# A change to a kernel

A Trainium2 kernel in raw Bass. Each change is traced through the code before it is run; then its result is given, and at the end why.

## The inputs

From the reference program:

~~~python
kernel_name = 'mk_perceiver_d1_seqx_r8_4116b9'
~~~

The reference program's inputs, by name, type and shape:

~~~text
x: float32 [4, 128, 128]
ctx_1024: float32 [4, 2048, 128]
mask_BxS2_bf1: bool [4, 2048]
L0_xattn_ln1_s: float32 [128]
L0_xattn_ln1_b: float32 [128]
L0_xattn_lnc_s: float32 [128]
L0_xattn_lnc_b: float32 [128]
L0_xattn_Wq: float32 [128, 1024]
L0_xattn_Wkv: float32 [128, 2048]
L0_xattn_null_kv: float32 [2, 64]
L0_xattn_Wo: float32 [1024, 128]
L0_xattn_lno_s: float32 [128]
L0_xattn_lno_b: float32 [128]
L0_attn_Wq: float32 [128, 128]
L0_attn_bq: float32 [128]
L0_attn_Wk: float32 [128, 128]
L0_attn_bk: float32 [128]
L0_attn_Wv: float32 [128, 128]
L0_attn_bv: float32 [128]
L0_attn_Wo: float32 [128, 128]
L0_attn_norm_w: float32 [8]
L0_ffn_ln_g: float32 [128]
L0_ffn_ln_b: float32 [128]
L0_ffn_attn_w: float32 [128, 128]
L0_ffn_attn_b: float32 [128]
L0_ffn_gate_w: float32 [128, 8]
L0_ffn_w1: float32 [8, 128, 512]
L0_ffn_b1: float32 [8, 512]
L0_ffn_w2: float32 [8, 512, 128]
L0_ffn_b2: float32 [8, 128]
L0_ffn_next_w: float32 [128, 128]
L0_ffn_next_b: float32 [128]
~~~

## The kernel

This version passes the check below. Parts that the changes do not touch are left out, as marked.

~~~python
from contextlib import ExitStack
import numpy as np
import concourse.bass as bass
from concourse import mybir
ALU = mybir.AluOpType
ACT = mybir.ActivationFunctionType
AX_X = mybir.AxisListType.X
F32 = mybir.dt.float32
F16 = mybir.dt.float16
U8 = mybir.dt.uint8
P = 128
B = 4
NCTX = 2048
JT = NCTX // P
NT = B * JT
H, DH = 16, 64
HT = H * DH // P
GH = 8
NG = B * H // GH
GW = GH * P
# ... lines 21 to 26 stand in the diff
E, FF = 8, 512
FT = FF // P
# ... lines 29 to 34 left out
R_BQKV, R_NEXTB, R_LNOS, R_LNOB, R_NW = 0, 3 * P, 4 * P, 5 * P, 6 * P
NROW = R_NW + D2
M_AW, M_NEXT, M_ATTN = 0, 4, 5
def build(nc, x, ctx_in, mask, Wq, Wkv, Wo, w1, w2, vectors, spread, squares, rope, out):
    with ExitStack() as ctx:
        def sb(name, shape, dt=F32):
            return ctx.enter_context(nc.sbuf_tensor(name, shape, dt))
        sems = {}
        def S(name):
            if name not in sems:
                sems[name] = ctx.enter_context(nc.semaphore(name))
            return sems[name]
        cx = sb("cx", [P, NT, P])
        ch = sb("ch", [P, NT, P], F16)
# ... lines 49 to 58 left out
        wvo = sb("wvo", [P, H, P + 1])
# ... lines 60 to 65 left out
        osum = cx[:, :, :].rearrange("p t d -> p (t d)")
# ... lines 67 to 82 left out
        xb = x_sb
# ... lines 84 to 86 left out
        ident = sb("ident", [P, P])
# ... lines 88 to 90 left out
        awT = sb("awT", [P, 4 * P])
        rowb = sb("rowb", [P, NROW])
        bqkv, nextb = rowb[:, R_BQKV:R_NEXTB], rowb[:, R_NEXTB:R_LNOS]
        lnos, lnob, nw = rowb[:, R_LNOS:R_LNOB], rowb[:, R_LNOB:R_NW], rowb[:, R_NW:NROW]
        late_w = sb("late_w", [P, 2, P])
        nextw, attnw = late_w[:, 0, :], late_w[:, 1, :]
        wm = sb("wm", [P, 3])
        rp = sb("rp", [P, 2 * D2])
        cosw = sb("cosw", [P, D2])
        sinw = sb("sinw", [P, D2])
        eps = sb("eps", [P, 5])
# ... lines 102 to 105 left out
        c0 = sb("c0", [P, P])
        stats = sb("stats", [P, JT, 6])
        stats2 = sb("stats2", [P, B, 6])
        mv = sb("mv", [P, JT, 2])
        mv2 = sb("mv2", [P, B, 2])
        sd = sb("sd", [P, JT])
        sd2 = sb("sd2", [P, B])
        rs = sb("rs", [P, JT])
        rs2 = sb("rs2", [P, B])
        sd3 = sb("sd3", [P, B])
        rs3 = sb("rs3", [P, B])
# ... lines 117 to 123 stand in the diff
        mall = sb("mall", [P, NHEADS], F16)
        pnull = sb("pnull", [P, NHEADS])
        ps = ctx.enter_context(nc.psum_tensor("ps", [P, 8, 512], F32))
        psf = ps[:, :, :].rearrange("p a n -> p (a n)")
        SC = [psf[:, 0:GW], psf[:, GW:2 * GW]]
# ... lines 129 to 165 stand in the diff
        hgh = arena[2][:, 0:1024].bitcast(F16)
        hgl = arena[2][:, 1024:2048].bitcast(F16)
        hb = ql[:, :].bitcast(F32)[:, 0:2048]
        hg = ql[:, :].bitcast(F32)[:, 2048:4096]
        yT = arena[0][:, 0:512]
# ... lines 171 to 176 stand in the diff
            return cols.rearrange("p (j o n) -> p o j n", o=2, n=P)
        UNITS = 2 * AHEAD
        QP = H // 2
# ... lines 180 to 191 left out
        T, V, A, G = nc.tensor, nc.vector, nc.scalar, nc.gpsimd
        @block.sync
        def _(sp):
# ... lines 195 to 217 left out
            sp.dma_start(late_w[:, :, :], squares[M_NEXT:M_ATTN + 1].rearrange("k p n -> p k n")).then_inc(S("late_in"), 16)
            sp.dma_start(rp[:, :], rope).then_inc(S("late_in"), 16)
            for b in range(1, B):
                sp.wait_ge(S("c_split"), b)
                rotate(b)
            sp.wait_ge(S("g_mm"), QP)
            sp.wait_ge(S("wvo_mm"), 2)
            sp.wait_ge(S("c0_mm"), 1)
            for k in range(4):
                if k:
                    sp.wait_ge(S("w_split"), k)
                if k < 2:
                    sp.dma_start(w_stage.rearrange("p (e f) -> p e f", e=4),
                                 w1[4 * k:4 * k + 4].rearrange("e d f -> d e f")).then_inc(S("w_in"), 16)
# ... lines 232 to 237 stand in the diff
            sp.wait_ge(S("stored"), 16)
        @block.gpsimd
        def _(gp):
            n = [0]
            def step(ins):
                n[0] += 1
                ins.then_inc(S("gp_step"), 1)
                gp.wait_ge(S("gp_step"), n[0])
# ... lines 246 to 276 left out
            for b in range(1, B):
# ... lines 278 to 282 left out
                gp.wait_ge(S(f"ctx_in{b}"), 16)
# ... lines 284 to 290 left out
                step(G.tensor_scalar(negmu, gp_sum[:, :, 0], -1.0 / P, 0.0, op0=ALU.mult, op1=ALU.add))
                step(G.tensor_tensor(xt, xt, negmu.unsqueeze(2).to_broadcast([P, JT, P]), ALU.add))
                step(G.tensor_tensor(gp_sq, xt, xt, ALU.mult))
# ... lines 294 to 300 stand in the diff
                step(G.tensor_tensor(clt, xt, cht, ALU.subtract))
                step(G.memset(clt[:, :, 0:1], 0.0))
                G.tensor_copy(cht[:, :, 0:1], mt_b.unsqueeze(2)).then_inc(S("c_split"), 1)
            gp.wait_ge(S("c_split"), B - 1)
            gp.wait_ge(S("g_mm"), QP)
            gp.wait_ge(S("wvo_mm"), 2)
            gp.wait_ge(S("c0_mm"), 1)
            for k in range(4):
                gp.wait_ge(S("w_in"), 16 * (k + 1))
                half = slice(4 * (k % 2), 4 * (k % 2) + 4)
                hi, lo = ((w1h, w1l) if k < 2 else (w2h, w2l))
                hi, lo = (w[:, half].rearrange("p e t n -> p (e t n)") for w in (hi, lo))
# ... lines 313 to 340 stand in the diff
            act.dma_start(wq, Wq).then_inc(S("wq_in"), 16)
            act.dma_start(wkv, Wkv).then_inc(S("wkv_in"), 16)
            act.dma_start(wo, Wo.rearrange("(t p) n -> p t n", p=P)).then_inc(S("wo_in"), 16)
            def root(name, dst, src, e, scale=1.0):
                act.wait_ge(S(name + "_var"), 1)
                A.activation(dst, src, ACT.Sqrt, bias=eps[:, e:e + 1], scale=scale).then_inc(S(name + "_sd"), 1)
            root("x", sd2[:, :], mv2[:, :, 1], 3, 1.0 + 1e-6)
            act.wait_ge(S("wqT_mm"), 1)
            A.activation(wqT, OB.rearrange("p (t n) -> p t n", t=HT), ACT.Copy).then_inc(S("wqT_ready"), 1)
            act.wait_ge(S("xnT_mm"), 1)
            A.activation(xnT, ps[:, 6, :], ACT.Identity, bias=col[:, V_LN1B:V_LN1B + 1],
                         scale=col[:, V_LN1S:V_LN1S + 1]).then_inc(S("xnT_ready"), 1)
            act.wait_ge(S("wkT_mm"), 1)
            A.activation(wkT.rearrange("p t d -> p (t d)"), SC[0], ACT.Copy, scale=QSCALE).then_inc(S("wkT_raw"), 1)
# ... lines 355 to 377 left out
            for what, k in opening:
# ... lines 379 to 384 left out
                elif what == "C":
                    act.wait_ge(S("c0_mm"), 1)
                    A.activation(c0[:, :], ps[:, 0, 0:P], ACT.Copy).then_inc(S("c0_ready"), 1)
                    A.activation(awT[:, :], ps[:, 1, :], ACT.Copy).then_inc(S("c0_ready"), 1)
                elif k % 2 and k >= 3:
                    row_to_slot(k // 2 - 1)
            def exps(s2, pr, with_row=False):
                act.wait_ge(S("qk"), pr * 2 + (s2 + 1))
                if not (isinstance(pr, int) and pr == 0):
                    act.wait_ge(S("pl_ready"), pr * 2 + (s2 - 1))
                A.activation(p32[:, s2, :], SC[s2], ACT.Exp).then_inc(S("p32_ready"), 1)
                if with_row:
                    row_to_slot(pr + (AHEAD - 1))
                if not (isinstance(pr, int) and pr == 0):
                    act.wait_ge(S("av"), pr * 2 + (s2 - 1))
# ... lines 400 to 447 stand in the diff
            for c in range(4):
                act.wait_ge(S("hb_ready"), c + 1)
                for dst in (hgh, hg):
                    A.activation(dst[:, c * 512:(c + 1) * 512], hb[:, c * 512:(c + 1) * 512], ACT.Gelu).then_inc(S("hg_ready"), 1)
            act.wait_ge(S("fo_ready"), 1)
            A.activation(fg, fo, ACT.Gelu).then_inc(S("fg_ready"), 1)
        @block.vector
        def _(dve):
            n = [0]
            def step(ins):
                n[0] += 1
                ins.then_inc(S("dve_step"), 1)
            def settle():
                dve.wait_ge(S("dve_step"), n[0])
# ... lines 462 to 472 stand in the diff
            def one_over(dst, src, name):
# ... lines 474 to 484 stand in the diff
            settle()
# ... lines 486 to 495 left out
            V.tensor_scalar(lmat[:, 1:P], dmat[:, 1:P], V_col(col, V_LNCS), None, op0=ALU.mult).then_inc(S("lmat"), 1)
            dve.wait_ge(S("mask_mm"), 1)
            V.tensor_copy(mcol[:, :], ps[:, 7, 0:NT]).then_inc(S("mask_col"), 1)
# ... lines 499 to 541 left out
                V.tensor_reduce(mx[:, m, half:half + 1], src, op=ALU.max, axis=AX_X, negate=True).then_inc(S("max_read"), 1)
            def head_max(h, m=0):
# ... lines 544 to 546 left out
                V.scalar_tensor_tensor(out=mall[:, bass.ds(h, 1)], in0=mt[:, :], scalar=SHIFT,
                                       in1=nneg[:, bass.ds(h, 1)], op0=ALU.add, op1=ALU.min).then_inc(S("m_ready"), 1)
# ... lines 549 to 554 left out
            V.tensor_tensor(xb[:, :, :], x_sb[:, :, :], lnob.unsqueeze(1).to_broadcast([P, B, P]),
                            ALU.add).then_inc(S("xb_ready"), 1)
            dve.sem_inc(S("sums_ready"), 1)
# ... lines 558 to 685 stand in the diff
            dve.wait_ge(S("z_mm"), 8)
            done(V.tensor_copy(zT, ps[:, 6, :]), "zT_ready")
# ... lines 688 to 728 left out
        def _(pe):
            def mm(o, a, b_, start=True, stop=True, **k):
                return T.matmul(o, a, b_, start=start, stop=stop, **k)
# ... lines 732 to 820 left out
            def qk(s2, pr):
                first = isinstance(pr, int) and pr == 0
# ... lines 823 to 832 left out
            def av(s2, pr, start=False, stop=False):
                pe.wait_ge(S("pl_ready"), pr * 2 + (s2 + 1))
                if start:
                    pe.wait_ge(S("sums_ready"), (pr >> 3) + 1)
# ... lines 837 to 844 left out
            def head_unit(pr, half):
                h = pr + AHEAD
                pe.wait_ge(S("max_read"), h * 2 + half)
# ... lines 848 to 864 stand in the diff
                pair(p1, p1 - 1, start=True)
                with pe.Fori(2, 8) as p:
                    pr = g * 8 + p
                    pair(pr, pr - 1)
                p8 = g * 8 + 8
# ... lines 870 to 914 stand in the diff
                b = hb_ // 2
# ... lines 916 to 937 stand in the diff
                        vcol = b * 512 + (q4 * 4 + j) * 32
# ... lines 939 to 950 stand in the diff
            for b in range(B):
                last = mm(ps[:, 0, b * P:(b + 1) * P], zT[:, b * P:(b + 1) * P], awT[:, 3 * P:4 * P])
# ... lines 953 to 991 left out
def _layout(inputs):
    def get(name):
        return np.ascontiguousarray(inputs[name])
# ... lines 995 to 1023 left out
~~~

## The check

Each version is built for the chip and then run in the instruction-level simulator with its race detector on. The run must end, and the outputs must be finite and agree with the reference within bounds. A version can fail by a data race, a semaphore race, a deadlock, NaN or inf, wrong values, a read of memory that it has not written, or a refusal by the build. The simulator fills memory that was never written with NaN and refuses most reads of bytes that still belong to an earlier tile. The race detector takes semaphore waits and drains, with what follows from them, as order. Queue order serves between TensorE's matmuls and transposes, except in the row-tile case below; on another engine it does not order a compute instruction's write after an earlier compute instruction's read, whatever the distance. It also counts as data races, when nothing orders them, two engines on one PSUM bank and 32-partition quadrant, reads included; two matmuls from different row tiles of one tiling mode into one bank and quadrant; and two Pool instructions in which different Q7 cores both read or both write the same 16 partitions, the cores being counted from each operand's start partition. A wait on an engine's compute instruction covers its earlier compute instructions. Most reads of SBUF or PSUM bytes last written under another tensor's name are refused, padding included.

## Change 1, to the kernel above

~~~diff
--- before.py
+++ after.py
@@ -21,6 +21,7 @@
 NHEADS = B * H
 PAIRS = NG * JT // 2
 AHEAD = 9
+LATE = NHEADS - AHEAD
 SHIFT = 60000.0
 QSCALE = H ** -0.5
 H2, D2 = 16, 8
@@ -117,7 +118,7 @@
         rmask = sb("rmask", [P, JT])
         nmr = sb("nmr", [P, JT])
         gp_col = sb("gp_col", [P, 4, JT])
-        mhalf = sb("mhalf", [P, JT])
+        mhalf = sb("mhalf", [P, DH])
         nneg = sb("nneg", [P, NHEADS])
         mx = sb("mx", [P, 2, 2])
         mt = sb("mt", [P, 1])
@@ -129,37 +130,33 @@
         OB = psf[:, 2 * GW:3 * GW]
         MB = psf[:, 3 * GW:4 * GW]
         arena = [t[:, :, :].rearrange("p t d -> p (t d)").bitcast(F32) for t in (ch, cl, cTh, cTl)]
-        zs = [arena[0][:, 0:2048], arena[0][:, 2048:4096], arena[2][:, 0:2048], arena[2][:, 2048:4096]]
-        zs = [t.rearrange("p (h n) -> p h n", h=H) for t in zs]
-        y_part = arena[3][:, 3456:3584]
-        y3 = arena[1][:, 0:512].rearrange("p (b n) -> p b n", b=B)
-        yh = arena[1][:, 512:1024].rearrange("p (b n) -> p b n", b=B)
-        x1 = arena[1][:, 1024:1536].rearrange("p (b n) -> p b n", b=B)
-        u = arena[1][:, 1536:2048].rearrange("p (b n) -> p b n", b=B)
-        x1u = arena[1][:, 2048:2560].rearrange("p (b n) -> p b n", b=B)
-        uT = arena[1][:, 2560:3072]
-        ident16 = arena[1][:, 3072:3072 + P // 2].bitcast(F16)
-        zT = arena[1][:, 3584:4096]
-        qk = arena[2][:, 0:1024]
-        val = arena[2][:, 1024:1536]
-        qk_sq = arena[2][:, 1536:2560]
-        cross = arena[2][:, 2560:3584]
-        qk3 = qk.rearrange("p (m d) -> p m d", d=D2)
-        cross3 = cross.rearrange("p (m d) -> p m d", d=D2)
+        zs = [a_[:, 0:2048].rearrange("p (h n) -> p h n", h=H) for a_ in (arena[0], arena[2])]
+        y3 = arena[0][:, 2048:2560].rearrange("p (b n) -> p b n", b=B)
+        yh = arena[0][:, 2560:3072].rearrange("p (b n) -> p b n", b=B)
+        x1 = arena[1][:, 0:512].rearrange("p (b n) -> p b n", b=B)
+        u = arena[1][:, 512:1024].rearrange("p (b n) -> p b n", b=B)
+        x1u = arena[1][:, 1024:1536].rearrange("p (b n) -> p b n", b=B)
+        uT = arena[1][:, 1536:2048]
+        ident16 = arena[1][:, 2048:2048 + P // 2].bitcast(F16)
+        zT = arena[1][:, 2112:2624]
+        y_part = arena[1][:, 2624:2752]
+        den = arena[1][:, 2752:2816]
+        rden = arena[1][:, 2816:2880]
+        qk = arena[2][:, 2048:3072]
         vz = arena[3][:, 0:2048]
+        cross = arena[3][:, 2048:2560]
+        qk_sq = arena[3][:, 2560:3072]
+        val = osum[:, 0:512]
+        qk_r = osum[:, 512:1536]
+        rms = osum[:, 1536:1664]
         lateh = ql[:, :].rearrange("p (a n) -> p a n", a=2)
         st = lateh[:, 0, :].rearrange("p (b s h c) -> p b s h c", b=B, s=2, h=H2)
         stT = lateh[:, 1, :].rearrange("p (b s g n) -> p b s g n", b=B, s=2, g=4)
-        qk_r = arena[3][:, 2048:3072]
-        rms = arena[3][:, 3072:3200]
-        rinv = arena[3][:, 3200:3328]
-        den = arena[3][:, 3328:3392]
-        rden = arena[3][:, 3392:3456]
         patt = qh[:, :].bitcast(F32).rearrange("p (s n) -> p s n", s=4)
         w3 = arena[1][:, 0:512].rearrange("p (b n) -> p b n", b=B)
         wh = arena[1][:, 512:1024].rearrange("p (b n) -> p b n", b=B)
-        x2 = arena[1][:, 1536:2048].rearrange("p (b n) -> p b n", b=B)
-        wnT = arena[1][:, 2560:3072]
+        x2 = arena[1][:, 3072:3584].rearrange("p (b n) -> p b n", b=B)
+        wnT = arena[1][:, 3584:4096]
         xaT = arena[0][:, 2048:2560]
         xah = arena[0][:, 2560:2816].bitcast(F16)
         xal = arena[0][:, 2816:3072].bitcast(F16)
@@ -171,6 +168,7 @@
         fo = arena[0][:, 512:1024].rearrange("p (b n) -> p b n", b=B)
         fg = arena[0][:, 1024:1536].rearrange("p (b n) -> p b n", b=B)
         fin = arena[0][:, 1536:2048].rearrange("p (b n) -> p b n", b=B)
+        ST_BANK = [4, 5, 5, 7]
         def by_parity(banks):
             return banks.rearrange("p (o j n) -> p o j n", o=2, n=P)
         def head_order(cols):
@@ -232,6 +230,12 @@
                 else:
                     sp.dma_start(w_stage.rearrange("p (a n) -> p a n", n=P),
                                  w2[4 * k - 8:4 * k - 4].rearrange("e (t p) n -> p (e t) n", p=P)).then_inc(S("w_in"), 16)
+            for n, (h0, h1) in enumerate(((0, 48), (48, 56))):
+                sp.wait_ge(S("sums_ready"), h1 // GH + 1)
+                if n:
+                    sp.wait_ge(S("den_in"), 16 * h0)
+                with sp.Fori(h0, h1) as h:
+                    sp.dma_start(den[:, bass.ds(h, 1)], osum[0:1, bass.ds(h * P, P)]).then_inc(S("den_in"), 16)
             o3 = out.rearrange("b t d -> t b d")
             sp.wait_ge(S("fin"), 1)
             sp.dma_start(o3, fin).then_inc(S("stored"), 16)
@@ -294,7 +298,7 @@
                 step(G.tensor_tensor(gp_sum, gp_sq[:, :, 0:DH], gp_sq[:, :, DH:P], ALU.add))
                 fold(gp_sum)
                 step(G.tensor_scalar(gp_col[:, 1, :], gp_sum[:, :, 0], 1.0 / P, 1e-6, op0=ALU.mult, op1=ALU.add))
-                step(G.tensor_tensor(gp_col[:, 2, :], gp_col[:, 1, :], mhalf[:, :], ALU.pow))
+                step(G.tensor_tensor(gp_col[:, 2, :], gp_col[:, 1, :], mhalf[:, 0:JT], ALU.pow))
                 step(G.tensor_tensor(gp_col[:, 3, :], gp_col[:, 2, :], mt_b, ALU.mult))
                 step(G.tensor_tensor(xt, xt, gp_col[:, 3, :].unsqueeze(2).to_broadcast([P, JT, P]), ALU.mult))
                 step(G.tensor_copy(cht, xt))
@@ -313,28 +317,59 @@
                 step(G.tensor_scalar(w_stage, w_stage, WSCALE, 0.0, op0=ALU.mult, op1=ALU.add))
                 step(G.tensor_copy(hi, w_stage))
                 G.tensor_tensor(lo, w_stage, hi, ALU.subtract).then_inc(S("w_split"), 1)
-            gp.wait_ge(S("sums_ready"), NG + 1)
+            gp.wait_ge(S("sums_ready"), 7)
             G.memset(vz, 0.0).then_inc(S("vz_clear"), 1)
-            gp.wait_ge(S("max_read"), 2 * NHEADS)
             G.memset(lateh[:, 0, :].bitcast(F32), 0.0).then_inc(S("st_clear"), 1)
             G.tensor_copy(ident16, ident[:, :]).then_inc(S("ident16"), 1)
-            for b in range(B // 2):
-                gp.wait_ge(S("zs_dve"), 2 * b + 2)
-                gp.wait_ge(S("zs_act"), 2 * b + 2)
-                for w in (8, 4, 2):
-                    step(G.tensor_tensor(zs[b][:, 0:w], zs[b][:, 0:w], zs[b][:, w:2 * w], ALU.add))
-                G.tensor_tensor(y3[:, b, :], zs[b][:, 0], zs[b][:, 1], ALU.add).then_inc(S("y_gp"), 1)
-            gp.wait_ge(S("rope_ready"), 1)
-            gp.wait_ge(S("qkv_ready"), 1)
-            G.tensor_tensor(cross3[:, :, 0::2], qk3[:, :, 1::2], sinw[:, 0::2].unsqueeze(1).to_broadcast([P, P, 4]),
-                            ALU.mult).then_inc(S("cross"), 1)
-            G.tensor_tensor(cross3[:, :, 1::2], qk3[:, :, 0::2], sinw[:, 1::2].unsqueeze(1).to_broadcast([P, P, 4]),
-                            ALU.mult).then_inc(S("cross"), 1)
-            for hb_ in range(1, 8, 2):
+            def sum_heads(n, b, heads, first):
+                gp.wait_ge(S("zs_read"), n)
+                w = heads // 2
+                while w > 1:
+                    step(G.tensor_tensor(zs[b % 2][:, first:first + w], zs[b % 2][:, first:first + w],
+                                         zs[b % 2][:, first + w:first + 2 * w], ALU.add))
+                    w //= 2
+                step(G.tensor_tensor(y3[:, b, :], zs[b % 2][:, first], zs[b % 2][:, first + 1], ALU.add))
+                G.tensor_tensor(y3[:, b, :], y3[:, b, :], c0[:, :], ALU.add).then_inc(S("y_gp"), 1)
+            def rsqrt(name, s_, dst, src, scale, e, w):
+                gp.wait_ge(S(name + "_var"), s_ + 1)
+                step(G.tensor_scalar(dst, src, scale, e, op0=ALU.mult, op1=ALU.add))
+                G.tensor_tensor(dst, dst, mhalf[:, 0:w], ALU.pow).then_inc(S(name + "_rs"), 1)
+            def norm_rs(name, s_, e):
+                rsqrt(name, s_, rs2[:, 2 * s_:2 * s_ + 2], mv2[:, 2 * s_:2 * s_ + 2, 1], 1.0, e, 2)
+            def cross_part(s_):
+                gp.wait_ge(S("rope_ready"), 1)
+                gp.wait_ge(S("qkv_ready"), s_ + 1)
+                c3 = cross.rearrange("p (m d) -> p m d", d=D2)
+                q3 = qk[:, s_ * 512:(s_ + 1) * 512].rearrange("p (m d) -> p m d", d=D2)
+                for k in range(2):
+                    G.tensor_tensor(c3[:, :, k::2], q3[:, :, 1 - k::2],
+                                    sinw[:, k::2].unsqueeze(1).to_broadcast([P, DH, 4]), ALU.mult).then_inc(S("cross"), 1)
+            def rms_rs(s_):
+                v = rms[:, s_ * DH:(s_ + 1) * DH]
+                rsqrt("rms", s_, v, v, 1.0 / D2, float(np.finfo(np.float32).eps), DH)
+            def causal_cut(hb_):
                 gp.wait_ge(S("squared"), hb_ + 1)
                 pv = patt[:, hb_ % 4, :].rearrange("p (h q) -> p h q", h=GH)
                 G.affine_select(out=pv, in_=pv, compare_op=ALU.is_ge, fill=0.0, base=0,
                                 pattern=[[0, GH], [1, P]], channel_multiplier=-1).then_inc(S("cut_gp"), 1)
+            sum_heads(4, 0, H, 0)
+            sum_heads(8, 1, H, 0)
+            norm_rs("y", 0, 1e-6)
+            norm_rs("x1", 0, 1e-5)
+            sum_heads(12, 2, H, 0)
+            sum_heads(14, 3, GH, 0)
+            cross_part(0)
+            rms_rs(0)
+            norm_rs("y", 1, 1e-6)
+            causal_cut(0)
+            norm_rs("x1", 1, 1e-5)
+            causal_cut(1)
+            causal_cut(2)
+            cross_part(1)
+            rms_rs(1)
+            causal_cut(3)
+            causal_cut(5)
+            causal_cut(7)
         @block.scalar
         def _(act):
             act.dma_start(x_sb[:, :, :], x.rearrange("b t d -> t b d")).then_inc(S("x_in"), 16)
@@ -400,48 +435,61 @@
                 A.activation(ph[:, s2, :], SC[s2], ACT.Exp).then_inc(S("ph_ready"), 1)
             exps(0, 0, True)
             exps(1, 0)
-            with act.Fori(1, NHEADS - AHEAD + 1) as pr:
+            with act.Fori(1, LATE + 1) as pr:
                 exps(0, pr, True)
-                exps(1, pr)
-            with act.Fori(NHEADS - AHEAD + 1, PAIRS) as pr:
-                exps(0, pr)
                 exps(1, pr)
             act.wait_ge(S("null_arg"), 1)
             A.activation(pnull[:, :], pnull[:, :], ACT.Exp).then_inc(S("pnull"), 1)
-            for g in range(NG):
-                act.wait_ge(S("rden"), g + 1)
-                for k in range(GH // 2, GH):
-                    last = A.activation(zs[g // 2][:, g % 2 * GH + k, :],
-                                        ps[:, 4 * (g % 2) + k // 2, k % 2 * (P + 1):k % 2 * (P + 1) + P], ACT.Copy,
-                                        scale=rden[:, g * GH + k:g * GH + k + 1])
-                last.then_inc(S("zs_act"), 1)
-            root("y", sd2[:, :], mv2[:, :, 1], 1)
-            root("x1", sd2[:, :], mv2[:, :, 1], 0)
-            act.wait_ge(S("uT_mm"), 1)
-            A.activation(uT, ps[:, 0, :], ACT.Copy).then_inc(S("uT_ready"), 1)
-            act.wait_ge(S("qkv_ready"), 1)
-            A.activation(qk_sq, qk, ACT.Square).then_inc(S("qk_squared"), 1)
-            root("rms", rinv, rms, 2, 1.0 / D2)
-            act.wait_ge(S("st_hi"), 1)
-            A.activation(st[:, :, 0, :, 2 * D2:3 * D2], st[:, :, 0, :, 0:D2], ACT.Copy).then_inc(S("st_copy"), 1)
-            A.activation(st[:, :, 1, :, D2:2 * D2], st[:, :, 1, :, 0:D2], ACT.Copy).then_inc(S("st_copy"), 1)
-            for b in range(1, B, 2):
+            def tokens_T(s_, bank):
+                act.wait_ge(S("uT_mm"), s_ + 1)
+                A.activation(uT[:, s_ * 2 * P:(s_ + 1) * 2 * P], ps[:, bank, 0:2 * P], ACT.Copy).then_inc(S("uT_ready"), 1)
+            def squares_of(s_):
+                act.wait_ge(S("qkv_ready"), s_ + 1)
+                A.activation(qk_sq, qk[:, s_ * 512:(s_ + 1) * 512], ACT.Square).then_inc(S("qk_squared"), 1)
+            def second_copies(s_):
+                act.wait_ge(S("st_hi"), s_ + 1)
+                b2 = slice(2 * s_, 2 * s_ + 2)
+                A.activation(st[:, b2, 0, :, 2 * D2:3 * D2], st[:, b2, 0, :, 0:D2], ACT.Copy).then_inc(S("st_copy"), 1)
+                A.activation(st[:, b2, 1, :, D2:2 * D2], st[:, b2, 1, :, 0:D2], ACT.Copy).then_inc(S("st_copy"), 1)
+            def parts_T(b):
                 act.wait_ge(S("stT_mm"), b + 1)
-                A.activation(stT[:, b].rearrange("p s g n -> p (s g n)"), ps[:, b, :].bitcast(F16),
+                A.activation(stT[:, b].rearrange("p s g n -> p (s g n)"), ps[:, ST_BANK[b], :].bitcast(F16),
                              ACT.Copy).then_inc(S(f"stT{b}"), 1)
-            act.wait_ge(S("val_ready"), 1)
-            act.wait_ge(S("vz_clear"), 1)
-            vz5 = vz.rearrange("p (b g x) -> p b g x", b=B, g=4)
-            v5 = val.rearrange("p (b n) -> p b n", b=B).rearrange("p b (g j d) -> p b g j d", g=4, d=D2)
-            for k in range(4):
-                A.activation(vz5[:, :, :, k * (32 + D2):k * (32 + D2) + D2], v5[:, :, :, k, :], ACT.Copy).then_inc(S("vz_ready"), 1)
-            act.wait_ge(S("wm_ready"), 1)
-            for hb_ in range(8):
+            def values(s_):
+                act.wait_ge(S("val_ready"), s_ + 1)
+                act.wait_ge(S("vz_clear"), 1)
+                vz5 = vz.rearrange("p (b g x) -> p b g x", b=B, g=4)
+                v5 = val.rearrange("p (b g j d) -> p b g j d", b=B, g=4, d=D2)
+                for k in range(4):
+                    A.activation(vz5[:, 2 * s_:2 * s_ + 2, :, k * (32 + D2):k * (32 + D2) + D2],
+                                 v5[:, 2 * s_:2 * s_ + 2, :, k, :], ACT.Copy).then_inc(S("vz_ready"), 1)
+            def square_pattern(hb_):
                 act.wait_ge(S("s2_mm"), hb_ + 1)
                 if hb_ >= 4:
                     act.wait_ge(S("z_mm"), hb_ - 3)
-                A.activation(patt[:, hb_ % 4, :], psf[:, (hb_ % 3) * GW:(hb_ % 3 + 1) * GW], ACT.Square,
-                             scale=wm[:, 2:3]).then_inc(S("squared"), 1)
+                A.activation(patt[:, hb_ % 4, :], SC[hb_ % 2], ACT.Square, scale=wm[:, 2:3]).then_inc(S("squared"), 1)
+            for pr in range(LATE + 1, PAIRS):
+                exps(0, pr)
+                if pr == PAIRS - 2:
+                    tokens_T(0, 6)
+                exps(1, pr)
+            squares_of(0)
+            second_copies(0)
+            parts_T(0)
+            parts_T(1)
+            act.wait_ge(S("wm_ready"), 1)
+            square_pattern(0)
+            values(0)
+            square_pattern(1)
+            tokens_T(1, 4)
+            square_pattern(2)
+            square_pattern(3)
+            squares_of(1)
+            second_copies(1)
+            parts_T(3)
+            values(1)
+            for hb_ in range(4, 8):
+                square_pattern(hb_)
             act.wait_ge(S("x2_var"), 1)
             A.activation(sd3[:, :], mv2[:, :, 1], ACT.Sqrt, bias=eps[:, 4:5], scale=1.0 + 1e-5).then_inc(S("wh_sd"), 1)
             root("x2", sd2[:, :], mv2[:, :, 1], 0)
@@ -462,11 +510,11 @@
             def done(ins, name, c=1):
                 ins.then_inc(S(name), 1)
                 dve.wait_ge(S(name), c)
-            def moments(src, name):
-                for t in range(B):
+            def moments(src, name, tiles=range(B)):
+                for t in tiles:
                     step(V.bn_stats(stats2[:, t, :], src[:, t, :]))
                 settle()
-                for t in range(B):
+                for t in tiles:
                     step(V.bn_aggr(mv2[:, t, :], stats2[:, t, :]))
                 settle()
                 dve.sem_inc(S(name + "_var"), 1)
@@ -474,11 +522,11 @@
                 dve.wait_ge(S(name + "_sd"), 1)
                 step(V.reciprocal(dst[:, :], src[:, :]))
                 settle()
-            def normalise(dst, src, r, ready):
-                for t in range(B):
+            def normalise(dst, src, r, ready, tiles=range(B)):
+                for t in tiles:
                     V.tensor_scalar(dst[:, t, :], src[:, t, :], mv2[:, t, 0:1], r[:, t:t + 1],
                                     op0=ALU.subtract, op1=ALU.mult).then_inc(S(ready), 1)
-                dve.wait_ge(S(ready), B)
+                dve.wait_ge(S(ready), tiles[-1] + 1)
             for i, e in enumerate((1e-5, 1e-6, float(np.finfo(np.float32).eps), 1e-11, 1e-10)):
                 step(V.memset(eps[:, i:i + 1], e))
             step(V.memset(qbias[:, :], 0.0))
@@ -558,128 +606,162 @@
             def lo_part(s2, pr):
                 dve.wait_ge(S("ph_ready"), pr * 2 + (s2 + 1))
                 V.tensor_tensor(pl[:, s2, :], p32[:, s2, :], ph[:, s2, :], ALU.subtract).then_inc(S("pl_ready"), 1)
-            def pair(pr, with_max=True, sums_of=None):
+            def scale_heads(n):
+                dve.wait_ge(S("zh_mm"), n + 1)
+                if n == 8:
+                    dve.wait_ge(S("y_gp"), 1)
+                if n == 12:
+                    dve.wait_ge(S("y_gp"), 2)
+                V.tensor_tensor(zs[n // 4 % 2][:, n % 4 * 4:n % 4 * 4 + 4], ps[:, 6 + n % 2, :].rearrange("p (h n) -> p h n", h=4),
+                                rden[:, 4 * n:4 * n + 4].unsqueeze(2).to_broadcast([P, 4, P]), ALU.mult).then_inc(S("zs_read"), 1)
+            def one_over_den(h0, h1, count):
+                if count:
+                    dve.wait_ge(S("den_in"), 16 * h1)
+                step(V.tensor_tensor(den[:, h0:h1], den[:, h0:h1], pnull[:, h0:h1], ALU.add))
+                settle()
+                step(V.reciprocal(rden[:, h0:h1], den[:, h0:h1]))
+                settle()
+            def two(s_):
+                return range(2 * s_, 2 * s_ + 2)
+            def out_norm(s_):
+                moments(y3, "y", two(s_))
+                for t in two(s_):
+                    step(V.scalar_tensor_tensor(out=yh[:, t, :], in0=y3[:, t, :], scalar=mv2[:, t, 0:1], in1=lnos,
+                                                op0=ALU.subtract, op1=ALU.mult))
+            def residual(s_):
+                dve.wait_ge(S("y_rs"), s_ + 1)
+                settle()
+                for t in two(s_):
+                    step(V.scalar_tensor_tensor(out=x1[:, t, :], in0=yh[:, t, :], scalar=rs2[:, t:t + 1], in1=xb[:, t, :],
+                                                op0=ALU.mult, op1=ALU.add))
+                settle()
+                moments(x1, "x1", two(s_))
+            def next_norm(s_):
+                dve.wait_ge(S("x1_rs"), s_ + 1)
+                normalise(u, x1, rs2, "u_ready", two(s_))
+            def keep_sum(s_):
+                b2 = slice(2 * s_, 2 * s_ + 2)
+                step(V.tensor_tensor(x1u[:, b2], x1[:, b2], u[:, b2], ALU.add))
+            def rope_tables():
+                dve.wait_ge(S("late_in"), 2 * 16)
+                step(V.tensor_reduce(wm[:, 0:1], nw, op=ALU.max, axis=AX_X, apply_absolute_value=True))
+                settle()
+                step(V.tensor_scalar(wm[:, 0:1], wm[:, 0:1], 1e-18, None, op0=ALU.max))
+                settle()
+                step(V.reciprocal(wm[:, 1:2], wm[:, 0:1]))
+                done(V.tensor_scalar(wm[:, 2:3], wm[:, 0:1], wm[:, 0:1], 1.0 / D2, op0=ALU.mult, op1=ALU.mult), "wm_ready")
+                settle()
+                step(V.tensor_scalar(cosw[:, :], nw, wm[:, 1:2], None, op0=ALU.mult))
+                settle()
+                step(V.tensor_tensor(sinw[:, 0::2], rp[:, 8:16:2], cosw[:, 1::2], ALU.mult))
+                step(V.tensor_tensor(sinw[:, 1::2], rp[:, 9:16:2], cosw[:, 0::2], ALU.mult))
+                settle()
+                done(V.tensor_tensor(cosw[:, :], rp[:, 0:8], cosw[:, :], ALU.mult), "rope_ready")
+            def rotated(s_):
+                return qk_r[:, s_ * 512:(s_ + 1) * 512].rearrange("p (m d) -> p m d", d=D2)
+            def rope_cos(s_):
+                q = qk[:, s_ * 512:(s_ + 1) * 512]
+                dve.wait_ge(S("qkv_mm"), s_ + 1)
+                done(V.tensor_tensor(q.rearrange("p (b n) -> p b n", b=2), ps[:, 7, :].rearrange("p (b n) -> p b n", b=2),
+                                     bqkv[:, 0:2 * P].unsqueeze(1).to_broadcast([P, 2, 2 * P]), ALU.add), "qkv_ready", s_ + 1)
+                step(V.tensor_tensor(rotated(s_), q.rearrange("p (m d) -> p m d", d=D2),
+                                     cosw[:, :].unsqueeze(1).to_broadcast([P, DH, D2]), ALU.mult))
+            def rope_squares(s_):
+                dve.wait_ge(S("val_mm"), s_ + 1)
+                V.tensor_tensor(val[:, s_ * 2 * P:(s_ + 1) * 2 * P].rearrange("p (b n) -> p b n", b=2),
+                                ps[:, [6, 4][s_], 2 * P:4 * P].rearrange("p (b n) -> p b n", b=2),
+                                bqkv[:, 2 * P:3 * P].unsqueeze(1).to_broadcast([P, 2, P]), ALU.add).then_inc(S("val_ready"), 1)
+                dve.wait_ge(S("qk_squared"), s_ + 1)
+                V.tensor_reduce(rms[:, s_ * DH:(s_ + 1) * DH], qk_sq.rearrange("p (m d) -> p m d", d=D2), op=ALU.add,
+                                axis=AX_X).then_inc(S("rms_var"), 1)
+            def rope_parts(s_):
+                rr = rotated(s_)
+                dve.wait_ge(S("cross"), 2 * s_ + 2)
+                settle()
+                step(V.tensor_tensor(rr, rr, cross.rearrange("p (m d) -> p m d", d=D2), ALU.add))
+                dve.wait_ge(S("rms_rs"), s_ + 1)
+                settle()
+                step(V.tensor_tensor(rr, rr, rms[:, s_ * DH:(s_ + 1) * DH].unsqueeze(2).to_broadcast([P, DH, D2]), ALU.mult))
+                settle()
+                dve.wait_ge(S("st_clear"), 1)
+                b2 = slice(2 * s_, 2 * s_ + 2)
+                r5 = qk_r.rearrange("p (b s h d) -> p b s h d", b=B, s=2, h=H2)[:, b2]
+                s5 = st[:, b2]
+                done(V.tensor_copy(st.rearrange("p b s h c -> p (b s h) c")[:, s_ * DH:(s_ + 1) * DH, 0:D2], rr), "st_hi", s_ + 1)
+                V.tensor_tensor(s5[:, :, 0, :, D2:2 * D2], r5[:, :, 0], s5[:, :, 0, :, 0:D2], ALU.subtract).then_inc(S("st_lo"), 1)
+                V.tensor_tensor(s5[:, :, 1, :, 2 * D2:3 * D2], r5[:, :, 1], s5[:, :, 1, :, 0:D2], ALU.subtract).then_inc(S("st_lo"), 1)
+            def pair(pr, with_max=True, sums_of=None, scaled=None, mid=(), end=()):
                 h = pr + AHEAD
                 if with_max:
                     unit_max(h, 0, MB)
+                if scaled is not None:
+                    scale_heads(2 * scaled)
                 lo_part(0, pr)
+                for f, s_ in mid:
+                    f(s_)
                 if sums_of is not None:
                     dve.wait_ge(S("av"), sums_of * JT + JT)
                     V.tensor_copy(osum[:, bass.ds(sums_of * GW, GW)], OB).then_inc(S("sums_ready"), 1)
                 if with_max:
                     unit_max(h, 1, MB)
                     head_max(h)
+                if scaled is not None:
+                    scale_heads(2 * scaled + 1)
                 lo_part(1, pr)
+                for f, s_ in end:
+                    f(s_)
             pair(0)
             with dve.Fori(0, NG - 2) as g:
                 with dve.Fori(1, 8) as p:
                     pair(g * 8 + p)
                 pair(g * 8 + 8, sums_of=g)
-            g = NG - 2
-            for p in range(1, 8):
-                pair(g * 8 + p, with_max=p < 8 - 1)
-            pair(g * 8 + 8, with_max=False, sums_of=g)
-            with dve.Fori(8 * (NG - 1) + 1, PAIRS) as pr:
-                pair(pr, with_max=False)
+            for pr in range(8 * (NG - 2) + 1, LATE):
+                pair(pr)
             dve.wait_ge(S("m_ready"), NHEADS)
             done(V.tensor_tensor(pnull[:, :], mall[:, :], nneg[:, :], ALU.subtract), "null_arg")
+            dve.wait_ge(S("pnull"), 1)
+            one_over_den(0, 48, 1)
+            mids = {LATE + 5: [(out_norm, 0)], LATE + 6: [(next_norm, 0)], LATE + 8: [(rope_cos, 0)]}
+            ends = {LATE + 5: [(residual, 0)], LATE + 6: [(keep_sum, 0)]}
+            for pr in range(LATE, PAIRS):
+                pair(pr, with_max=False, sums_of=NG - 2 if pr == 8 * (NG - 1) else None,
+                     scaled=pr - LATE if pr < LATE + 7 else None, mid=mids.get(pr, ()), end=ends.get(pr, ()))
+                if pr == LATE + 2:
+                    rope_tables()
+                if pr == LATE + 3:
+                    one_over_den(48, 56, 2)
+            rope_squares(0)
             dve.wait_ge(S("av"), NG * JT)
             V.tensor_copy(osum[:, (NG - 1) * GW:NG * GW], OB).then_inc(S("sums_ready"), 1)
-            dve.wait_ge(S("pnull"), 1)
-            def spread_sum(b):
-                step(V.tensor_tensor(y3[:, b, :], y3[:, b, :], c0[:, :], ALU.add))
-                settle()
-                step(V.bn_stats(stats2[:, b, :], y3[:, b, :]))
-            for g in range(NG):
-                b = g // 2
-                dve.wait_ge(S("zh_mm"), g + 1)
-                set_ = ps[:, 4 * (g % 2):4 * (g % 2) + 4, 0:2 * (P + 1)].rearrange("p a (c n) -> p a c n", c=2)
-                dv = den[:, g * GH:(g + 1) * GH]
-                rv = rden[:, g * GH:(g + 1) * GH]
-                step(V.tensor_tensor(dv.rearrange("p (a c) -> p a c", c=2), set_[:, :, :, P],
-                                     pnull[:, g * GH:(g + 1) * GH].rearrange("p (a c) -> p a c", c=2), ALU.add))
-                settle()
-                step(V.reciprocal(rv, dv))
-                settle()
-                dve.sem_inc(S("rden"), 1)
-                zv = zs[b][:, g % 2 * GH:g % 2 * GH + GH // 2, :].rearrange("p (a c) n -> p a c n", c=2)
-                for c in range(2):
-                    rb = rv.rearrange("p (a c) -> p a c", c=2)[:, 0:2, c:c + 1].to_broadcast([P, 2, P])
-                    step(V.tensor_tensor(zv[:, :, c, :], set_[:, 0:2, c, 0:P], rb, ALU.mult))
-                settle()
-                dve.sem_inc(S("zs_dve"), 1)
-                if b >= B // 2:
-                    dve.wait_ge(S("zs_act"), g + 1)
-                    zg = zs[b][:, g % 2 * GH:(g % 2 + 1) * GH, :].rearrange("p h n -> p n h")
-                    if g % 2 == 0:
-                        step(V.tensor_reduce(y3[:, b, :], zg, op=ALU.add, axis=AX_X))
-                    else:
-                        step(V.tensor_reduce(y_part, zg, op=ALU.add, axis=AX_X))
-                        settle()
-                        step(V.tensor_tensor(y3[:, b, :], y3[:, b, :], y_part, ALU.add))
-                        settle()
-                        spread_sum(b)
-                if g in (5, 6):
-                    dve.wait_ge(S("y_gp"), g - 4)
-                    spread_sum(g - 5)
-            settle()
-            for t in range(B):
-                step(V.bn_aggr(mv2[:, t, :], stats2[:, t, :]))
-            settle()
-            dve.sem_inc(S("y_var"), 1)
-            for t in range(B):
-                step(V.scalar_tensor_tensor(out=yh[:, t, :], in0=y3[:, t, :], scalar=mv2[:, t, 0:1], in1=lnos,
-                                            op0=ALU.subtract, op1=ALU.mult))
-            one_over(rs2, sd2, "y")
-            for t in range(B):
-                step(V.scalar_tensor_tensor(out=x1[:, t, :], in0=yh[:, t, :], scalar=rs2[:, t:t + 1], in1=xb[:, t, :],
-                                            op0=ALU.mult, op1=ALU.add))
-            settle()
-            moments(x1, "x1")
-            one_over(rs2, sd2, "x1")
-            normalise(u, x1, rs2, "u_ready")
-            step(V.tensor_tensor(x1u, x1, u, ALU.add))
-            dve.wait_ge(S("late_in"), 2 * 16)
-            step(V.tensor_reduce(wm[:, 0:1], nw, op=ALU.max, axis=AX_X, apply_absolute_value=True))
-            settle()
-            step(V.tensor_scalar(wm[:, 0:1], wm[:, 0:1], 1e-18, None, op0=ALU.max))
-            settle()
-            step(V.reciprocal(wm[:, 1:2], wm[:, 0:1]))
-            done(V.tensor_scalar(wm[:, 2:3], wm[:, 0:1], wm[:, 0:1], 1.0 / D2, op0=ALU.mult, op1=ALU.mult), "wm_ready")
-            settle()
-            step(V.tensor_scalar(cosw[:, :], nw, wm[:, 1:2], None, op0=ALU.mult))
-            settle()
-            step(V.tensor_tensor(sinw[:, 0::2], rp[:, 8:16:2], cosw[:, 1::2], ALU.mult))
-            step(V.tensor_tensor(sinw[:, 1::2], rp[:, 9:16:2], cosw[:, 0::2], ALU.mult))
-            settle()
-            done(V.tensor_tensor(cosw[:, :], rp[:, 0:8], cosw[:, :], ALU.mult), "rope_ready")
-            dve.wait_ge(S("qkv_mm"), 1)
-            done(V.tensor_tensor(qk.rearrange("p (b n) -> p b n", b=B), ps[:, 1:5, 0:2 * P],
-                                 bqkv[:, 0:2 * P].unsqueeze(1).to_broadcast([P, B, 2 * P]), ALU.add), "qkv_ready")
-            rr = qk_r.rearrange("p (m d) -> p m d", d=D2)
-            step(V.tensor_tensor(rr, qk3, cosw[:, :].unsqueeze(1).to_broadcast([P, P, D2]), ALU.mult))
-            dve.wait_ge(S("qk_squared"), 1)
-            done(V.tensor_reduce(rms, qk_sq.rearrange("p (m d) -> p m d", d=D2), op=ALU.add, axis=AX_X), "rms_var")
-            dve.wait_ge(S("rms_sd"), 1)
-            step(V.reciprocal(rms, rinv))
-            dve.wait_ge(S("cross"), 2)
-            step(V.tensor_tensor(rr, rr, cross3, ALU.add))
-            settle()
-            step(V.tensor_tensor(rr, rr, rms.unsqueeze(2).to_broadcast([P, P, D2]), ALU.mult))
-            settle()
-            dve.wait_ge(S("st_clear"), 1)
-            r5 = qk_r.rearrange("p (b s h d) -> p b s h d", b=B, s=2, h=H2)
-            done(V.tensor_copy(st.rearrange("p b s h c -> p (b s h) c")[:, :, 0:D2], rr), "st_hi")
-            V.tensor_tensor(st[:, :, 0, :, D2:2 * D2], r5[:, :, 0], st[:, :, 0, :, 0:D2], ALU.subtract).then_inc(S("st_lo"), 1)
-            V.tensor_tensor(st[:, :, 1, :, 2 * D2:3 * D2], r5[:, :, 1], st[:, :, 1, :, 0:D2], ALU.subtract).then_inc(S("st_lo"), 1)
-            dve.wait_ge(S("val_mm"), 1)
-            V.tensor_tensor(val.rearrange("p (b n) -> p b n", b=B), ps[:, 5, :].rearrange("p (b n) -> p b n", b=B),
-                            bqkv[:, 2 * P:3 * P].unsqueeze(1).to_broadcast([P, B, P]), ALU.add).then_inc(S("val_ready"), 1)
-            for b in range(0, B, 2):
-                dve.wait_ge(S("stT_mm"), b + 1)
-                V.tensor_copy(stT[:, b].rearrange("p s g n -> p (s g n)"), ps[:, b, :].bitcast(F16)).then_inc(S(f"stT{b}"), 1)
+            rope_parts(0)
+            dve.wait_ge(S("zh_mm"), 15)
+            set_ = ps[:, 0:4, 0:2 * (P + 1)].rearrange("p a (c n) -> p a c n", c=2)
+            last8 = slice(NHEADS - GH, NHEADS)
+            step(V.tensor_copy(den[:, last8].rearrange("p (a c) -> p a c", c=2), set_[:, :, :, P]))
+            settle()
+            one_over_den(NHEADS - GH, NHEADS, 0)
+            zv = zs[1][:, GH:2 * GH].rearrange("p (a c) n -> p a c n", c=2)
+            for c in range(2):
+                rb = rden[:, last8].rearrange("p (a c) -> p a c", c=2)[:, :, c:c + 1].to_broadcast([P, 4, P])
+                step(V.tensor_tensor(zv[:, :, c, :], set_[:, :, c, 0:P], rb, ALU.mult))
+            settle()
+            dve.sem_inc(S("zs_last"), 1)
+            step(V.tensor_reduce(y_part, zs[1][:, GH:2 * GH].rearrange("p h n -> p n h"), op=ALU.add, axis=AX_X))
+            settle()
+            dve.wait_ge(S("y_gp"), B)
+            step(V.tensor_tensor(y3[:, B - 1, :], y3[:, B - 1, :], y_part, ALU.add))
+            settle()
+            out_norm(1)
+            residual(1)
+            next_norm(1)
+            keep_sum(1)
+            rope_cos(1)
+            rope_squares(1)
+            rope_parts(1)
+            dve.wait_ge(S("stT_mm"), 3)
+            V.tensor_copy(stT[:, 2].rearrange("p s g n -> p (s g n)"), ps[:, ST_BANK[2], :].bitcast(F16)).then_inc(S("stT2"), 1)
             dve.wait_ge(S("causal"), 1)
-            for hb_ in range(0, 8, 2):
+            for hb_ in (4, 6):
                 dve.wait_ge(S("squared"), hb_ + 1)
                 pv = patt[:, hb_ % 4, :].rearrange("p (h q) -> p h q", h=GH)
                 V.tensor_tensor(pv, pv, causal[:, :].unsqueeze(1).to_broadcast([P, GH, P]), ALU.mult).then_inc(S("cut_dve"), 1)
@@ -848,17 +930,51 @@
                 if half == 0:
                     pe.wait_ge(S("cT_ready"), (h >> 4) * 32 + 16)
                 max_unit(h, half, MB)
-            def pair(pr, prev, with_max=True, start=False, stop=False):
+            def late_work(n):
+                if n < 14:
+                    if n >= 2:
+                        pe.wait_ge(S("zs_read"), n - 1)
+                    else:
+                        pe.wait_ge(S("max_read"), 2 * NHEADS)
+                    if n == 12:
+                        pe.wait_ge(S("sums_ready"), NG)
+                    for k in range(4 * n, 4 * n + 4):
+                        last = mm(ps[:, 6 + n % 2, k % 4 * P:(k % 4 + 1) * P], osum[:, k * P:(k + 1) * P], wvo[:, k % H, 0:P])
+                    last.then_inc(S("zh_mm"), 1)
+                elif n == 14:
+                    pe.wait_ge(S("zs_read"), 13)
+                    tokens_T(0, 6)
+                elif n == 15:
+                    pe.wait_ge(S("zs_read"), 14)
+                    project(0, 6)
+            def tokens_T(s_, bank):
+                for b in range(2):
+                    pe.wait_ge(S("u_ready"), 2 * s_ + b + 1)
+                    last = T.transpose(ps[:, bank, b * P:(b + 1) * P], u[:, 2 * s_ + b, :], ident[:, :])
+                last.then_inc(S("uT_mm"), 1)
+            def project(s_, bank):
+                pe.wait_ge(S("uT_ready"), s_ + 1)
+                for b in range(2):
+                    last = mm(ps[:, 7, b * 2 * P:(b + 1) * 2 * P], uT[:, (2 * s_ + b) * P:(2 * s_ + b + 1) * P], awT[:, 0:2 * P])
+                last.then_inc(S("qkv_mm"), 1)
+                for b in range(2):
+                    last = mm(ps[:, bank, (2 + b) * P:(3 + b) * P], uT[:, (2 * s_ + b) * P:(2 * s_ + b + 1) * P], awT[:, 2 * P:3 * P])
+                last.then_inc(S("val_mm"), 1)
+            def pair(pr, prev, with_max=True, start=False, stop=False, late=None):
                 qk(0, pr)
                 if prev is not None:
                     av(0, prev, start=start)
                 if with_max:
                     head_unit(pr, 0)
+                if late is not None:
+                    late_work(2 * late)
                 qk(1, pr)
                 if prev is not None:
                     av(1, prev, stop=stop)
                 if with_max:
                     head_unit(pr, 1)
+                if late is not None:
+                    late_work(2 * late + 1)
             pair(0, None)
             with pe.Fori(0, NG - 2) as g:
                 p1 = g * 8 + 1
@@ -870,45 +986,23 @@
                 pe.wait_ge(S("row_ready"), p8 * 16 + 128)
                 pe.wait_ge(S("cT_ready"), (p8 >> 4) * 32 + 32)
                 pair(p8, p8 - 1, stop=True)
-            g = NG - 2
-            for p in range(1, 8):
-                pr = g * 8 + p
-                pair(pr, pr - 1, with_max=p < 7, start=p == 1)
-            pe.wait_ge(S("row_ready"), NHEADS * 16)
-            pair(8 * (NG - 1), 8 * (NG - 1) - 1, with_max=False, stop=True)
-            pair(8 * (NG - 1) + 1, 8 * (NG - 1), with_max=False, start=True)
-            with pe.Fori(8 * (NG - 1) + 2, PAIRS) as pr:
-                pair(pr, pr - 1, with_max=False)
+            for pr in range(8 * (NG - 2) + 1, PAIRS):
+                if pr == 8 * (NG - 1):
+                    pe.wait_ge(S("row_ready"), NHEADS * 16)
+                pair(pr, pr - 1, with_max=pr < LATE, start=pr % 8 == 1, stop=pr % 8 == 0,
+                     late=pr - LATE if pr >= LATE else None)
             av(0, PAIRS - 1)
             av(1, PAIRS - 1, stop=True)
             pe.wait_ge(S("sums_ready"), NG + 1)
-            for g in range(NG):
-                if g >= 2:
-                    pe.wait_ge(S("zs_dve"), g - 1)
-                    pe.wait_ge(S("zs_act"), g - 1)
-                for k in range(GH):
-                    last = mm(ps[:, 4 * (g % 2) + k // 2, k % 2 * (P + 1):(k % 2 + 1) * (P + 1)],
-                              osum[:, g * GW + k * P:g * GW + (k + 1) * P], wvo[:, g % 2 * GH + k, :])
-                last.then_inc(S("zh_mm"), 1)
-            for b in range(B):
-                pe.wait_ge(S("u_ready"), b + 1)
-                last = T.transpose(ps[:, 0, b * P:(b + 1) * P], u[:, b, :], ident[:, :])
-            last.then_inc(S("uT_mm"), 1)
-            pe.wait_ge(S("uT_ready"), 1)
-            for b in range(B):
-                last = mm(ps[:, 1 + b, 0:2 * P], uT[:, b * P:(b + 1) * P], awT[:, 0:2 * P])
-            last.then_inc(S("qkv_mm"), 1)
-            for b in range(B):
-                last = mm(ps[:, 5, b * P:(b + 1) * P], uT[:, b * P:(b + 1) * P], awT[:, 2 * P:3 * P])
-            last.then_inc(S("val_mm"), 1)
-            pe.wait_ge(S("st_lo"), 2)
-            pe.wait_ge(S("st_copy"), 2)
-            pe.wait_ge(S("ident16"), 1)
-            for b in range(B):
+            for k in range(GH):
+                last = mm(ps[:, k // 2, k % 2 * (P + 1):(k % 2 + 1) * (P + 1)],
+                          osum[:, (NHEADS - GH + k) * P:(NHEADS - GH + k + 1) * P], wvo[:, GH + k, :])
+            last.then_inc(S("zh_mm"), 1)
+            def parts_T(b):
                 for s_ in range(2):
                     for q4 in range(4):
                         at = (s_ * 4 + q4) * P
-                        last = T.transpose(ps[:, b, :].bitcast(F16)[:, at:at + P],
+                        last = T.transpose(ps[:, ST_BANK[b], :].bitcast(F16)[:, at:at + P],
                                            st[:, b, s_, 4 * q4:4 * q4 + 4, :].rearrange("p h c -> p (h c)"), ident16)
                 last.then_inc(S("stT_mm"), 1)
             def scores2(hb_):
@@ -916,22 +1010,24 @@
                 if hb_ % 2 == 0:
                     pe.wait_ge(S(f"stT{b}"), 1)
                 if hb_ == 0:
-                    pe.wait_ge(S("stT1"), 1)
-                if hb_ == 1:
-                    pe.wait_ge(S("stT2"), 1)
-                    pe.wait_ge(S("stT3"), 1)
-                if hb_ >= 3:
-                    pe.wait_ge(S("squared"), hb_ - 2)
+                    pe.wait_ge(S("zs_last"), 1)
+                if hb_ >= 2:
+                    pe.wait_ge(S("squared"), hb_ - 1)
                 for q4 in range(4):
                     for jl in range(2):
                         j = hb_ % 2 * 2 + jl
                         r = slice(32 * j, 32 * j + 32)
-                        last = mm(ps[:, hb_ % 3 * 2 + jl, q4 * P:(q4 + 1) * P], stT[r, b, 1, q4, :], stT[r, b, 0, q4, :],
+                        last = mm(ps[:, hb_ % 2 * 2 + jl, q4 * P:(q4 + 1) * P], stT[r, b, 1, q4, :], stT[r, b, 0, q4, :],
                                   tile_position=(32 * j, 0))
                 last.then_inc(S("s2_mm"), 1)
             def weighted(hb_):
                 b, half = hb_ // 2, hb_ % 2
-                pe.wait_ge(S("cut_gp" if half else "cut_dve"), b + 1)
+                if hb_ in (4, 6):
+                    pe.wait_ge(S("cut_dve"), hb_ // 2 - 1)
+                else:
+                    pe.wait_ge(S("cut_gp"), {0: 1, 1: 2, 2: 3, 3: 4, 5: 5, 7: 6}[hb_])
+                if half == 0:
+                    pe.wait_ge(S("vz_ready"), 4 * (b // 2 + 1))
                 for jl in range(2):
                     for q4 in range(4):
                         j = 2 * half + jl
@@ -939,12 +1035,30 @@
                         last = mm(ps[32 * q4:32 * q4 + 32, 6, b * P:(b + 1) * P], vz[:, vcol:vcol + 32],
                                   patt[:, hb_ % 4, (jl * 4 + q4) * P:(jl * 4 + q4 + 1) * P], start=j == 0, stop=j == 3)
                 last.then_inc(S("z_mm"), 1)
-            for hb_ in range(8):
+            pe.wait_ge(S("st_lo"), 2)
+            pe.wait_ge(S("st_copy"), 2)
+            pe.wait_ge(S("ident16"), 1)
+            parts_T(0)
+            parts_T(1)
+            scores2(0)
+            scores2(1)
+            scores2(2)
+            weighted(0)
+            tokens_T(1, 4)
+            scores2(3)
+            weighted(1)
+            project(1, 4)
+            weighted(2)
+            weighted(3)
+            pe.wait_ge(S("st_lo"), 4)
+            pe.wait_ge(S("st_copy"), 4)
+            parts_T(2)
+            parts_T(3)
+            scores2(4)
+            scores2(5)
+            for hb_ in (6, 7):
                 scores2(hb_)
-                if hb_ == 2:
-                    pe.wait_ge(S("vz_ready"), 4)
-                if hb_ >= 2:
-                    weighted(hb_ - 2)
+                weighted(hb_ - 2)
             weighted(6)
             weighted(7)
             pe.wait_ge(S("zT_ready"), 1)
~~~

### Trace

1. The diff in order.
 - `LATE = NHEADS - AHEAD` = 64 - 9 = 55. `mhalf` grows from JT = 16 to DH = 64 columns.
 - Arena views are re-cut: `zs` has two slots, `y3`/`yh` sit in arena[0], `den`, `x1`, `u` and others in arena[1], `qk` in arena[2], `vz`, `cross` and `qk_sq` in arena[3], and `val`, `qk_r` and `rms` in `osum`.
 - sync: DMAs fill `den` from row 0 of `osum`, counted by `den_in`.
 - gpsimd: vz and st are cleared at `sums_ready` 7, the `max_read` wait goes, and `sum_heads`, `rsqrt`, `cross_part` and `causal_cut` arrive.
 - scalar: pnull moves to after pair 55, and the tail is split in halves.
 - vector: `scale_heads`, `one_over_den`, and `out_norm` and its followers run inside pairs 55 to 63.
 - tensor: `late_work` on banks 6 and 7, then reordered transposes, scores and weighted sums.

2. Arena reuse. Each arena is 4096 fp32 columns, 1024 per batch if the tiles lie in order. Are batches 0 to 2 free when first overwritten? `sums_ready` starts at 1 and gains one per group, so 7 means groups 0 to 5, whose `av` runs through pair 47. Later pairs 48 to 63 are group 6 or 7, that is batch 3, columns 3072 to 4095. `den` ends at 2816, `vz` at 2048, `qk` at 3072. Closed by `gp.wait_ge(S("sums_ready"), 7)` on gpsimd and by the equal wait, 48 // 8 + 1 = 7, on sync.

3. The removed `max_read` wait. The st memset covers `lateh[:, 0, :]`, the first 4096 fp16 columns of `ql`, heads 0 to 31 in head order. Max units still open then are for heads 57 and up. The second half, `stT`, is written only after `stT_mm`, at the PE tail. No overlap appears in the printed lines.

4. `den_in`. The first loop issues 48 DMAs, total 768. The second issues 8 more, total 896. Can an early increment of the second loop fill the first wait? The `if n:` branch waits for `16 * h0` = 768 before issuing, so 768 is met only by the full first set. `one_over_den(0, 48, 1)` waits 768 and `one_over_den(48, 56, 2)` waits 896. Not a semaphore race. The source [1,128] and destination [128,1] both hold 128 elements, and the source row is the mask channel's sum.

5. Start of the late part. Vector finishes pair 54 (`max_read` = 128), issues `null_arg` and waits for `pnull`. Scalar issues pnull after `exps(1, 55)`, which needs `pl_ready` 110 and `av` 110, both served by pair 54's `lo_part(1)`, plus qk of pair 55. PE's `late_work(0)` stands before `qk(1, 55)` and waits `max_read` 128, already met. No cycle.

6. PSUM banks 6 and 7. For n = 2, PE waits `zs_read` 1, that is `scale_heads(0)` done with bank 6. For n = 13 it waits 12, so n = 11 has been read. n = 12 waits `sums_ready` 8, so heads 48 to 55 are in `osum`. n = 14 and 15 wait 13 and 14. These agree with the reads.

7. Slots of `zs`. n = 0 to 3 fill slot 0 (batch 0), n = 4 to 7 slot 1 (batch 1), n = 8 to 11 slot 0, n = 12 and 13 slot 1. Before n = 8 vector waits `y_gp` 1, gpsimd's finish of batch 0. Before n = 12 it waits `y_gp` 2. Both reuses of `zs` are covered.

8. Who orders the reads of `y3`? Gpsimd writes `y3[:, 0, :]` under `sum_heads(4, 0, H, 0)` and `y3[:, 1, :]` under `sum_heads(8, 1, H, 0)`. The last write of each is `G.tensor_tensor(y3[:, b, :], y3[:, b, :], c0[:, :], ALU.add).then_inc(S("y_gp"), 1)`. Batch 1 is therefore complete only at `y_gp` = 2. The reader is `out_norm(0)`, whose `moments(y3, "y", two(0))` runs bn_stats on tiles 0 and 1, with no wait in front.

9. When does that run? `mids` has `LATE + 5: [(out_norm, 0)]`, pair 60. The call gives `scaled=pr - LATE`: pair 59 handles n = 8 and 9, pair 60 n = 10 and 11, pair 61 n = 12 and 13. The order in pair 60 is `scale_heads(10)`, `lo_part(0, 60)`, then `out_norm(0)`. Vector has by then waited only for `y_gp` 1, at n = 8. The wait for 2 comes at n = 12, one pair later.

10. Could another engine carry the order? `lo_part(0, 60)` waits `ph_ready`. Scalar's `exps` wait qk, pl and av. PE waits `zs_read`, `sums_ready`, `u_ready` and such, and its first `u_ready` wait is at n = 14. Sync's printed waits at that stage are `sums_ready` and `den_in`. Gpsimd increments that vector sees before pair 60 are `y_gp` 1 and signals older than `sum_heads(8, ...)`. `zs_read` runs the other way, from vector to gpsimd. Nothing orders the batch 1 write of `y3` before the bn_stats and `scalar_tensor_tensor` reads. The engines are independent processors joined only by semaphores, as the Trainium skill (The Big Picture) states. The suspicion stands: `y3[:, 1, :]`, arena[0] columns 2176 to 2303, is written by gpsimd and read by vector unordered.

11. Could timing save it? Gpsimd starts batch 1 after `zs_read` 8, in pair 58, so the sum may often finish before pair 60. Between two engines the detector takes only waits and drains, with what follows from them, as order, so a lucky arrival does not help.

12. Remaining places, briefly. The second half waits `dve.wait_ge(S("y_gp"), B)` before it touches y3[3], covering y3[2] too. `val` and `qk_r` overwrite `osum` heads 0 to 11 after `val_mm` and `qkv_mm`, which follow the head matmuls on PE. `rsqrt` waits its `_var` count, and vector waits `_rs` before reading. `mhalf`'s fill is in left-out lines.

13. Weighing. The only fault found is the missing order on `y3[:, 1, :]` at pair 60. It is unordered on every schedule and met before the outputs. The forecast is that the run is stopped for a data race between gpsimd's `y3` add and vector's bn_stats.

Verdict before the run: it fails with a data race (chance of passing: 7 in 100).

### Result

The version failed with a data race.

~~~text
RaceCondition: Single-core race (core 0)
READ(ch) without proper synchronization with prior op WRITE(ch) which is Pool instruction #137, but this READ is only synchronized with Pool instructions through #132.
Prior Instruction I-408 :  PL TensorTensor wait:S[gp_step]>=98 out=[dt.float32@ch_set+2176:[[4096, 128], [1, 128]]] in=[dt.float32@ch_set+2176:[[4096, 128], [1, 128]], dt.float32@c0_set:[[128, 128], [1, 128]]] op=AluOpType.add  update:S[y_gp]++1
Current Instruction I-1220 : DVE BNStats out=[dt.float32@stats2_set+6:[[24, 128], [1, 6]]] in=[dt.float32@ch_set+2176:[[4096, 128], [1, 128]]]  update:S[dve_step]++1
~~~

## Trying a fix

Steps 8 to 10 found this: Pool #137 is batch 1's `c0` add at `ch_set+2176`, and DVE I-1220 is `out_norm(0)`'s bn_stats on it. #132 ends batch 0; five instructions follow for batch 1. `out_norm` must wait for `y_gp` 2, or 4 for its second half.

~~~diff
--- before.py
+++ after.py
@@ -625,4 +625,5 @@
                 return range(2 * s_, 2 * s_ + 2)
             def out_norm(s_):
+                dve.wait_ge(S("y_gp"), 2 * s_ + 2)
                 moments(y3, "y", two(s_))
                 for t in two(s_):
~~~

The wait asks for counts 2 and 4, so gpsimd's writes to both tiles are complete before each half is read. It closes no cycle: batch 1's sum needs only `zs_read` 8, reached in pair 58, and gpsimd asks for `y_var` only afterwards. For the second half `y_gp` 4 is already met. The remaining risk is a later fault hidden by this stop, perhaps in the tail or in the left-out fill of `mhalf`. Chance of passing: 82 in 100.

The patched version passed the check.

The run confirms that the wait closes the race and that no second fault stopped the simulator; the patched version was not run on a chip. It cures the fault. It gives up the overlap of tile 0's bn_stats with batch 1's sum. The wait for 2 at n = 12 is now redundant. Pool's queue also puts `sums_ready` 7 and `zs_read` 4 before batch 1's sum; vector's own queue reaches both before `zs_read` 8, so neither closes a cycle.

## Why change 1 failed

The deciding rule is the check's: between two engines only semaphore waits and drains, with what follows from them, count as order. The Trainium skill (The Big Picture) likewise calls unsynced concurrent access a real hazard, so a chip could normalise a partial sum; how often is not run. Before the change `if g in (5, 6)` put `dve.wait_ge(S("y_gp"), g - 4)` in front of each `spread_sum(g - 5)`, so each of these batches had its own count.

The trace in hindsight. Steps 8 to 10 decided it, and they hold. The counts recompute: `den_in` 768 and 896, `max_read` 128, `pl_ready` 110, `zs_read` 8 in pair 58. The stopped run answers step 10's question whether another signal carried the order: none did. Step 12 leaves the fill of `mhalf` to left-out lines, and step 4's reading of row 0 as the mask channel's sum rests partly on them; the patched version passed with both as they are.

To carry over. When work is moved earlier into a pipelined loop, compare the count its reader has already waited for with the count that the last tile it reads needs. A wait placed for reuse of the source slots (here `y_gp` 1 at n = 8) may cover only the earlier tile of the result.
